# A change to a kernel

A Trainium2 kernel in Tile for eight cores. Each change is traced through the code before it is run; then its result is given, and at the end why.

## The reference

~~~python
import numpy as np
import jax
import jax.numpy as jnp
def _softmax(x, axis=-1):
    return jax.nn.softmax(x, axis=axis)
def _gelu(x):
    return jax.nn.gelu(x, approximate=True)
def _silu(x):
    return jax.nn.silu(x)
def _sigmoid(x):
    return jax.nn.sigmoid(x)
def _layernorm(x, axis=-1, eps=1e-05):
    m = jnp.mean(x, axis=axis, keepdims=True)
    v = jnp.var(x, axis=axis, keepdims=True)
    return (x - m) / jnp.sqrt(v + eps)
def _scatter_add(tgt, idx, src, axis=0):
    return tgt.at[idx].add(src)
def _segment_sum(src, seg, n):
    return jax.ops.segment_sum(src, seg, n)
kernel_name = 'mk_prb_d1_jaxref_r4_5a2ba7'
def setup_float32(seed: int=0):
    np.random.seed(seed)
    _w = jnp.asarray
    def _L0_attn_setup():
        import jax, jax.numpy as jnp
        import numpy as np
        DIM = 512
        N_HEADS = 16
        KV_RANK = 128
        NOPE = 128
        ROPE = 64
        VDIM = 128
        QK_HEAD = NOPE + ROPE
        THETA = 10000.0
        EPS = 1e-06
        SCALE = QK_HEAD ** (-0.5)
        NEG_INF = -1e+30
        def precompute_freqs(seq_len, head_dim, theta=THETA):
            freqs = 1.0 / theta ** (np.arange(0, head_dim, 2, dtype=np.float32) / head_dim)
            ang = np.outer(np.arange(seq_len, dtype=np.float32), freqs)
            return (jnp.asarray(np.cos(ang)), jnp.asarray(np.sin(ang)))
        def apply_rope(x, cos, sin):
            x2 = x.reshape(*x.shape[:-1], -1, 2)
            x0, x1 = (x2[..., 0], x2[..., 1])
            c = cos[None, :, None, :]
            s = sin[None, :, None, :]
            r0 = x0 * c - x1 * s
            r1 = x0 * s + x1 * c
            return jnp.stack([r0, r1], axis=-1).reshape(x.shape)
        def rmsnorm(x, w, eps=EPS):
            rms = jnp.sqrt(jnp.mean(x * x, axis=-1, keepdims=True) + eps)
            return x / rms * w
        key = jax.random.key(0)
        ks = jax.random.split(key, 5)
        B, S = (2, 512)
        sc = lambda n: 1.0 / np.sqrt(n)
        return {'x': jax.random.normal(ks[0], (B, S, DIM), jnp.float32), 'wq': jax.random.normal(ks[1], (N_HEADS * QK_HEAD, DIM), jnp.float32) * sc(DIM), 'wkv_a': jax.random.normal(ks[2], (KV_RANK + ROPE, DIM), jnp.float32) * sc(DIM), 'wkv_b': jax.random.normal(ks[3], (N_HEADS * (NOPE + VDIM), KV_RANK), jnp.float32) * sc(KV_RANK), 'wo': jax.random.normal(ks[4], (DIM, N_HEADS * VDIM), jnp.float32) * sc(N_HEADS * VDIM), 'kv_norm_w': jnp.ones((KV_RANK,), jnp.float32)}
    _L0_attn_in = _L0_attn_setup()
    def _L0_ffn_setup():
        import jax, jax.numpy as jnp
        import numpy as np
        B, S, D_IN, D_OUT = (4, 512, 512, 512)
        EPS = 1e-10
        key = jax.random.key(0)
        kx, kw, kb = jax.random.split(key, 3)
        x = jax.random.normal(kx, (B, S, D_IN), dtype=jnp.float32)
        weight = jax.random.normal(kw, (D_OUT, D_IN), dtype=jnp.float32) * 0.02
        bias = jax.random.normal(kb, (D_OUT,), dtype=jnp.float32) * 0.02
        return {'x': x, 'weight': weight, 'bias': bias}
    _L0_ffn_in = _L0_ffn_setup()
    _d = {'L0_attn_x': _L0_attn_in['x'], 'L0_attn_wq': _L0_attn_in['wq'], 'L0_attn_wkv_a': _L0_attn_in['wkv_a'], 'L0_attn_wkv_b': _L0_attn_in['wkv_b'], 'L0_attn_wo': _L0_attn_in['wo'], 'L0_attn_kv_norm_w': _L0_attn_in['kv_norm_w'], 'L0_ffn_weight': _L0_ffn_in['weight'], 'L0_ffn_bias': _L0_ffn_in['bias']}
    _x0 = _d['L0_attn_x']
    _d['L0_attn_x'] = jax.random.normal(jax.random.fold_in(jax.random.key(0), 1), (1, 2048, 512), dtype=_x0.dtype)
    del _x0
    return _d
def reference_float32(L0_attn_x, L0_attn_wq, L0_attn_wkv_a, L0_attn_wkv_b, L0_attn_wo, L0_attn_kv_norm_w, L0_ffn_weight, L0_ffn_bias):
    def _L0_attn_ref(x, wq, wkv_a, wkv_b, wo, kv_norm_w):
        import jax, jax.numpy as jnp
        import numpy as np
        DIM = 512
        N_HEADS = 16
        KV_RANK = 128
        NOPE = 128
        ROPE = 64
        VDIM = 128
        QK_HEAD = NOPE + ROPE
        THETA = 10000.0
        EPS = 1e-06
        SCALE = QK_HEAD ** (-0.5)
        NEG_INF = -1e+30
        def precompute_freqs(seq_len, head_dim, theta=THETA):
            freqs = 1.0 / theta ** (np.arange(0, head_dim, 2, dtype=np.float32) / head_dim)
            ang = np.outer(np.arange(seq_len, dtype=np.float32), freqs)
            return (jnp.asarray(np.cos(ang)), jnp.asarray(np.sin(ang)))
        def apply_rope(x, cos, sin):
            x2 = x.reshape(*x.shape[:-1], -1, 2)
            x0, x1 = (x2[..., 0], x2[..., 1])
            c = cos[None, :, None, :]
            s = sin[None, :, None, :]
            r0 = x0 * c - x1 * s
            r1 = x0 * s + x1 * c
            return jnp.stack([r0, r1], axis=-1).reshape(x.shape)
        def rmsnorm(x, w, eps=EPS):
            rms = jnp.sqrt(jnp.mean(x * x, axis=-1, keepdims=True) + eps)
            return x / rms * w
        B, S, _ = x.shape
        cos, sin = precompute_freqs(S, ROPE)
        q = (x @ wq.T).reshape(B, S, N_HEADS, QK_HEAD)
        q_nope, q_pe = (q[..., :NOPE], q[..., NOPE:])
        q_pe = apply_rope(q_pe, cos, sin)
        kv = x @ wkv_a.T
        kv_lat, k_pe = (kv[..., :KV_RANK], kv[..., KV_RANK:])
        k_pe = apply_rope(k_pe[:, :, None, :], cos, sin)[:, :, 0, :]
        wkv_b_h = wkv_b.reshape(N_HEADS, NOPE + VDIM, KV_RANK)
        q_lat = jnp.einsum('bshd,hdc->bshc', q_nope, wkv_b_h[:, :NOPE])
        kv_cache = rmsnorm(kv_lat, kv_norm_w)
        scores = (jnp.einsum('bshc,btc->bsht', q_lat, kv_cache) + jnp.einsum('bshr,btr->bsht', q_pe, k_pe)) * SCALE
        causal = jnp.tril(jnp.ones((S, S), bool))
        scores = jnp.where(causal[None, :, None, :], scores, NEG_INF)
        attn = jax.nn.softmax(scores, axis=-1)
        out_lat = jnp.einsum('bsht,btc->bshc', attn, kv_cache)
        out = jnp.einsum('bshc,hdc->bshd', out_lat, wkv_b_h[:, NOPE:])
        return out.reshape(B, S, N_HEADS * VDIM) @ wo.T
    def _L0_ffn_ref(x, weight, bias):
        import jax, jax.numpy as jnp
        import numpy as np
        B, S, D_IN, D_OUT = (4, 512, 512, 512)
        EPS = 1e-10
        scale = jnp.mean(jnp.abs(weight))
        w_t = jnp.clip(jnp.round(weight / (scale + EPS)), -1.0, 1.0)
        w_ste = weight + jax.lax.stop_gradient(w_t * scale - weight)
        return jnp.einsum('bsi,oi->bso', x, w_ste) + bias
    x = L0_attn_x
    xn = _layernorm(x, axis=-1)
    x = x + _L0_attn_ref(xn, L0_attn_wq, L0_attn_wkv_a, L0_attn_wkv_b, L0_attn_wo, L0_attn_kv_norm_w) + _L0_ffn_ref(xn, L0_ffn_weight, L0_ffn_bias)
    return x
_drawn_inputs = setup_float32
def setup_float32(seed=0):
    import zlib
    import numpy as np
    out = dict(_drawn_inputs(seed))
    spreads = {'L0_attn_kv_norm_w': (1.0, 0.2)}
    factors = {'L0_ffn_bias': 3.017}
    for name, (base, spread) in spreads.items():
        noise = np.random.default_rng([zlib.crc32(name.encode()), seed]).standard_normal(out[name].shape)
        drawn = base * np.exp(spread * noise) if base else spread * noise
        out[name] = jnp.asarray(drawn.astype(out[name].dtype))
    for name, factor in factors.items():
        out[name] = (out[name] * factor).astype(out[name].dtype)
    return out
def setup_inputs():
    return {k: jnp.asarray(v).astype(jnp.bfloat16) for k, v in setup_float32(0).items()}
def reference(**inputs):
    out = reference_float32(**{k: v.astype(jnp.float32) for k, v in inputs.items()})
    return jax.tree.map(lambda v: v.astype(jnp.bfloat16), out)
~~~

## The kernel

This version passes the check below.

~~~python
import numpy as np
import concourse.bass as bass
from concourse import mybir
from concourse.libnrt import PhysicalAddress
from concourse.replica_groups import get_dma_mask_from_physical, logical_to_physical_core_id
BF = mybir.dt.bfloat16
F32 = mybir.dt.float32
ALU = mybir.AluOpType
ACTF = mybir.ActivationFunctionType
AX = mybir.AxisListType
ET = mybir.EngineType
S, D, H = 2048, 512, 16
NOPE, ROPE, KV = 128, 64, 128
QKH = NOPE + ROPE
SCALE = float(QKH ** -0.5)
GROUPS = [list(range(8))]
def input_shard_spec():
    ax = ("core_a", "core_b", "hbm")
    return {"L0_attn_wo": (None, ax), "L0_attn_wq": (ax, None), "L0_attn_wkv_b": (ax, None)}
def _tables():
    bf = mybir.dt.np(BF)
    freqs = 1.0 / 10000.0 ** (np.arange(0, ROPE, 2, dtype=np.float32) / ROPE)
    ang = np.outer(np.arange(S, dtype=np.float32), freqs).astype(np.float32)
    cos, sin = np.cos(ang), np.sin(ang)
    c2 = np.repeat(cos, 2, axis=1)
    s2 = np.repeat(sin, 2, axis=1)
    s2[:, 0::2] *= -1.0
    cr = c2.reshape(256, 8, 64)
    sr = s2.reshape(256, 8, 64)
    qt = np.zeros((8, 128, 2, 256), np.float32)
    kt = np.zeros((8, 128, 2, 2, 64), np.float32)
    for r in range(8):
        for u in range(2):
            qt[r, 64 * u:64 * u + 64, 0] = cr[:, r].T
            qt[r, 64 * u:64 * u + 64, 1] = sr[:, r].T
        kt[r, :, 0] = cr[:, r].reshape(2, 128, 64).transpose(1, 0, 2)
        kt[r, :, 1] = sr[:, r].reshape(2, 128, 64).transpose(1, 0, 2)
    mask = np.zeros((8, 128, 16), np.float32)
    for r in range(8):
        for rr in range(8):
            for i in range(16):
                for ii in range(16):
                    mask[r, rr * 16 + i, ii] = 1.0 if (8 * i + rr) <= (8 * ii + r) else 0.0
    ident = np.eye(128, dtype=np.float32)
    perm = np.zeros((128, 128), np.float32)
    for p in range(128):
        perm[p, p ^ 1] = 1.0
    cst = np.concatenate([ident, perm], axis=1)
    pos = (8 * np.arange(128).reshape(8, 1, 16) + np.arange(8).reshape(1, 8, 1)).reshape(1024).astype(np.float32)
    own = (8 * np.arange(128).reshape(1, 128, 1) + np.arange(8).reshape(8, 1, 1)).astype(np.float32)
    return qt.astype(bf), kt, mask.astype(bf), cst.astype(bf), pos, own
def kernel(tc, ins, outs):
    with tc.manual_schedule():
        _kernel(tc, ins, outs)
def _kernel(tc, ins, outs):
    nc = tc.nc
    x, wq = ins["L0_attn_x"], ins["L0_attn_wq"]
    wkva, wkvb, wo = ins["L0_attn_wkv_a"], ins["L0_attn_wkv_b"], ins["L0_attn_wo"]
    kvw, fw, fb = ins["L0_attn_kv_norm_w"], ins["L0_ffn_weight"], ins["L0_ffn_bias"]
    out = outs[0]
    qt_np, kt_np, mask_np, cst_np, pos_np, own_np = _tables()
    qt_d = nc.inline_tensor(qt_np, name="qtab")
    kt_d = nc.inline_tensor(kt_np, name="ktab")
    mask_d = nc.inline_tensor(mask_np, name="masktab")
    cst_d = nc.inline_tensor(cst_np, name="csttab")
    pos_d = nc.inline_tensor(pos_np, name="postab")
    own_d = nc.inline_tensor(own_np, name="owntab")
    with tc.sbuf_pool(name="sb", bufs=1) as sb, tc.psum_pool(name="ps", bufs=1) as pp:
        def T(shape, dt, name, bufs=1):
            return sb.tile(shape, dt, name=name, tag=name, bufs=bufs)
        def PS(tag, shape, dt=F32):
            return pp.tile(shape, dt, name="ps_" + tag, tag=tag, bufs=2 if tag == "sc" else 1)
        cst = T([128, 256], BF, "cst")
        ident, perm = cst[:, 0:128], cst[:, 128:256]
        wbo = T([128, 2, 2, 128], BF, "wbo")
        wqn = T([128, 2, 512], BF, "wqn")
        wqp = T([128, 512], BF, "wqp")
        wa = T([128, 2, 512], BF, "wa")
        x_sb = T([128, 2, 512], BF, "x_sb")
        kt = T([128, 2, 2, 64], F32, "kt")
        qt = T([128, 2, 256], BF, "qt")
        mask = T([128, 16], BF, "mask")
        kvw_b = T([128, 128], BF, "kvw_b")
        wo_sb = T([128, 4, 256], BF, "wo_sb")
        fw_sb = T([128, 4, 512], BF, "fw_sb")
        fw_own = T([64, 512], BF, "fw_own")
        fb_b = T([128, 512], BF, "fb_b")
        wqv = wq[:, :].rearrange("(h e) i -> e h i", e=QKH)
        wbv = wkvb[:, :].rearrange("(h two d) k -> two d h k", h=2, two=2)
        nc.scalar.dma_start(out=wqn[:, 0], in_=wqv[0:128, 0])
        nc.scalar.dma_start(out=wbo[:, :, 0], in_=wbv[0])
        nc.scalar.dma_start(out=cst[:], in_=cst_d[:, :])
        pid = nc.sync.partition_id()
        xv = x[0].rearrange("(b p r) d -> r p b d", b=2, r=8)
        for b in range(2):
            nc.sync.dma_start(out=x_sb[:, b], in_=xv[bass.ds(pid, 1), :, b][0])
        nc.sync.dma_start(out=wqn[:, 1], in_=wqv[0:128, 1])
        nc.gpsimd.dma_start(out=wa[:, 0], in_=wkva[0:128, :])
        nc.gpsimd.dma_start(out=wa[0:64, 1], in_=wkva[128:192, :])
        nc.gpsimd.dma_start(out=wqp[0:64], in_=wqv[128:192, 0])
        nc.gpsimd.dma_start(out=wqp[64:128], in_=wqv[128:192, 1])
        nc.sync.dma_start(out=kt[:], in_=kt_d[:, :, :, :, :][bass.ds(pid, 1)][0])
        nc.sync.dma_start(out=kvw_b[:], in_=kvw[:].unsqueeze(0).to_broadcast([128, 128]))
        ones = T([128, 128], BF, "ones")
        onesf = T([128, 128], F32, "onesf")
        nc.vector.memset(ones[:], 1.0)
        nc.vector.memset(onesf[:], 1.0)
        warm = T([128, 2], F32, "warm")
        nc.scalar.activation(warm[:, 0:1], onesf[:, 0:1], ACTF.Sqrt)
        wp = [T([128, 8, 512], BF, "wp%d" % u) for u in range(2)]
        wqpT = T([128, 8, 512], BF, "wqpT")
        kall = T([128, 8, 512], BF, "kall")
        kvt4 = T([128, 2, 8, 128], BF, "kvt")
        kvt = kvt4[:].rearrange("p b j c -> p (b j) c")
        wov = T([128, 8, 1024], BF, "wov")
        wtT = T([128, 8, 256], BF, "wtT")
        ccm = tc.collective(replica_groups=GROUPS, shared_outs=[wp[0][:], wp[1][:], wqpT[:], kall[:], wov[:], wtT[:], kvt4[:]], sems=7)
        cc = ccm.__enter__()
        def bcast(k, dst, src):
            inc = cc.remote_dma_broadcast_einops(dst[:], src[:], remote_sem=cc.sems[k], repeat="R p f -> S p R f")
            return lambda: cc.wait_inc(cc.sems[k], inc, acquire=[dst[:]])
        wpm = [T([128, 512], BF, "wpm%d" % u) for u in range(2)]
        def spin(n):
            pw = PS("av", [128, 128])
            for k in range(n):
                nc.tensor.matmul(pw[:], ones[:], ones[:], start=True, stop=True)
        def absorb(u):
            pw = PS("sc", [128, 4, 128])
            for k in range(4):
                nc.tensor.matmul(pw[:, k], wqn[:, u, 128 * k:128 * k + 128], wbo[:, u, 0], start=True, stop=True)
            nc.scalar.copy(wpm[u][:], pw[:].rearrange("p k c -> p (k c)"))
        st = T([128, 2, 6], F32, "st")
        mv = T([128, 2, 2], F32, "mv")
        rstd = T([128, 2], F32, "rstd")
        xn = T([128, 2, 512], BF, "xn")
        xnT = T([128, 4, 256], BF, "xnT")
        waT = T([128, 4, 192], BF, "waT")
        wqpm = T([128, 512], BF, "wqpm")
        for b in range(2):
            nc.vector.bn_stats(out=st[:, b], in_=x_sb[:, b])
        for b in range(2):
            nc.vector.bn_aggr(out=mv[:, b], in_=st[:, b])
        nc.vector.tensor_single_scalar(rstd[:], mv[:, :, 1], 1e-5, ALU.add)
        spin(22)
        absorb(0)
        spin(14)
        w_wp0 = bcast(0, wp[0], wpm[0])
        nc.scalar.activation(rstd[:], rstd[:], ACTF.Sqrt)
        nc.vector.reciprocal(rstd[:], rstd[:])
        for b in range(2):
            nc.vector.tensor_scalar(xn[:, b], x_sb[:, b], mv[:, b, 0:1], rstd[:, b:b + 1], ALU.subtract, ALU.mult)
        pt = PS("y", [128, 4, 256], BF)
        for k in range(4):
            nc.tensor.transpose(pt[:, k, 0:128], wa[:, 0, 128 * k:128 * k + 128], ident)
            nc.tensor.transpose(pt[:, k, 128:192], wa[0:64, 1, 128 * k:128 * k + 128], ident[0:64, 0:64])
        nc.scalar.copy(waT[:], pt[:, :, 0:192])
        absorb(1)
        w_wp1 = bcast(1, wp[1], wpm[1])
        spin(4)
        for b in range(2):
            pt = PS("av", [128, 4, 128], BF) if b == 0 else PS("l", [128, 4, 128], BF)
            for k in range(4):
                nc.tensor.transpose(pt[:, k], xn[:, b, 128 * k:128 * k + 128], ident)
            if b == 0:
                nc.vector.tensor_copy(xnT[:, :, 0:128], pt[:])
            else:
                nc.scalar.copy(xnT[:, :, 128:256], pt[:])
        pt = PS("y", [128, 512], BF)
        for k in range(4):
            nc.tensor.transpose(pt[:, 128 * k:128 * k + 128], wqp[:, 128 * k:128 * k + 128], ident)
        nc.vector.tensor_copy(wqpm[:], pt[:])
        w_pe = bcast(2, wqpT, wqpm)
        kvp = PS("av", [128, 2, 512])
        for b in range(2):
            for k in range(4):
                nc.tensor.matmul(kvp[:, b, 0:192], xnT[:, k, 128 * b:128 * b + 128], waT[:, k], start=k == 0, stop=k == 3)
        ss = T([128, 2], F32, "ss")
        junk = T([128, 2048], F32, "junk")
        rr = T([128, 2], F32, "rr")
        kvn = T([128, 2, 128], BF, "kvn")
        kr1 = T([128, 2, 64], F32, "kr1")
        kr2 = T([128, 2, 64], F32, "kr2")
        kpe = T([128, 2, 2, 64], BF, "kpe")
        for b in range(2):
            nc.scalar.activation(junk[:, 0:128], kvp[:, b, 0:128], ACTF.Square, accum_out=ss[:, b:b + 1])
        kp = kvp[:, :, 128:192]
        kp2 = kp.rearrange("p b (k two) -> p b k two", two=2)
        kr2v = kr2[:].rearrange("p b (k two) -> p b k two", two=2)
        sv = kt[:, 1].rearrange("p b (k two) -> p b k two", two=2)
        nc.vector.tensor_tensor(kr1[:], kp, kt[:, 0], ALU.mult)
        nc.vector.tensor_scalar(rr[:], ss[:], 1.0 / 128.0, 1e-6, ALU.mult, ALU.add)
        nc.scalar.activation(rr[:], rr[:], ACTF.Sqrt)
        nc.scalar.activation(warm[:, 1:2], ss[:, 0:1], ACTF.Exp, scale=0.0)
        nc.vector.reciprocal(rr[:], rr[:])
        nc.vector.tensor_tensor(kr2v[:, :, :, 0], kp2[:, :, :, 1], sv[:, :, :, 0], ALU.mult)
        nc.vector.tensor_tensor(kr2v[:, :, :, 1], kp2[:, :, :, 0], sv[:, :, :, 1], ALU.mult)
        nc.vector.tensor_tensor(kpe[:], kr1[:].unsqueeze(2).to_broadcast([128, 2, 2, 64]), kr2[:].unsqueeze(2).to_broadcast([128, 2, 2, 64]), ALU.add)
        for b in range(2):
            nc.vector.scalar_tensor_tensor(kvn[:, b], kvp[:, b, 0:128], rr[:, b:b + 1], kvw_b[:], ALU.mult, ALU.mult)
        qT = T([128, 16, 256], BF, "qT")
        def qchunk(c4):
            pq = PS("sc", [128, 4, 256])
            for jj in range(4):
                u, p = divmod(4 * c4 + jj, 8)
                for k in range(4):
                    nc.tensor.matmul(pq[:, jj], wp[u][:, p, 128 * k:128 * k + 128], xnT[:, k], start=k == 0, stop=k == 3)
            nc.vector.tensor_copy(qT[:, 4 * c4:4 * c4 + 2], pq[:, 0:2])
            nc.scalar.copy(qT[:, 4 * c4 + 2:4 * c4 + 4], pq[:, 2:4])
        w_wp0()
        qchunk(0)
        qchunk(1)
        kmine = T([128, 512], BF, "kmine")
        pt = PS("l", [128, 4, 128], BF)
        for b in range(2):
            nc.tensor.transpose(pt[:, 2 + b], kpe[:, b].rearrange("p u e -> p (u e)"), ident)
        for b in range(2):
            nc.tensor.transpose(pt[:, b], kvn[:, b], ident)
        nc.vector.tensor_copy(kmine[:], pt[:].rearrange("p a t -> p (a t)"))
        w_k = bcast(3, kall, kmine)
        inc = 0
        for b in range(2):
            inc += cc.remote_dma_broadcast_einops(kvt4[:, b], kvn[:, b], remote_sem=cc.sems[6], repeat="R (j i) c -> S (R i) j c", sizes={"i": 16})
        w_wp1()
        w_pe()
        w_k()
        cc.wait_inc(cc.sems[6], inc, acquire=[kvt4[:]])
        nc.gpsimd.dma_start(out=wbo[:, :, 1], in_=wbv[1])
        nc.gpsimd.dma_start(out=wo_sb[:], in_=wo[:, :].rearrange("(b p) e -> p b e", p=128))
        nc.gpsimd.dma_start(out=fw_sb[:], in_=fw[:, :].rearrange("(b p) i -> p b i", p=128))
        nc.gpsimd.dma_start(out=fb_b[:], in_=fb[:].unsqueeze(0).to_broadcast([128, 512]))
        nc.sync.dma_start(out=qt[:], in_=qt_d[:, :, :, :][bass.ds(pid, 1)][0])
        nc.sync.dma_start(out=mask[:], in_=mask_d[:, :, :][bass.ds(pid, 1)][0])
        nc.sync.dma_start(out=fw_own[:], in_=fw[:, :].rearrange("(r o) i -> r o i", r=8)[bass.ds(pid, 1)][0])
        qchunk(2)
        qchunk(3)
        kT = T([128, 2, 16, 8, 16], BF, "kT")
        for a in range(2):
            for hj in range(2):
                src = kall[:, :, 256 * a + 128 * hj:256 * a + 128 * hj + 128].rearrange("c r (j i) -> c j r i", i=16)
                nc.vector.tensor_copy(kT[:, a, 8 * hj:8 * hj + 8], src)
        def kblk(a, j):
            return kT[:, a, j].rearrange("c r i -> c (r i)")
        qr = T([128, 8, 256], BF, "qr")
        qa = T([128, 8, 256], BF, "qa")
        qpe = T([128, 8, 256], BF, "qpe")
        half = {}
        def qpe_mm(c2, jjs, tag="sc"):
            if jjs[0] == 0:
                half[c2] = PS(tag, [128, 4, 256])
            for jj in jjs:
                for k in range(4):
                    nc.tensor.matmul(half[c2][:, jj], wqpT[:, 4 * c2 + jj, 128 * k:128 * k + 128], xnT[:, k], start=k == 0, stop=k == 3)
        def qpe_copy(c2):
            pq = half[c2]
            sl = slice(4 * c2, 4 * c2 + 4)
            if c2 == 0:
                nc.scalar.copy(qr[:, 0:2], pq[:, 0:2])
                nc.scalar.copy(qr[:, 2:4], pq[:, 2:4])
                for hf in range(2):
                    nc.gpsimd.tensor_tensor(qa[:, 2 * hf:2 * hf + 2], qr[:, 2 * hf:2 * hf + 2], qt[:, 0:1].to_broadcast([128, 2, 256]), ALU.mult)
            else:
                nc.scalar.copy(qr[:, sl], pq[:])
                nc.vector.tensor_tensor(qa[:, sl], qr[:, sl], qt[:, 0:1].to_broadcast([128, 4, 256]), ALU.mult)
        def qpe_rot(c2):
            pq2 = [PS("l", [128, 2, 256]), PS("y", [128, 2, 256])]
            sls = [slice(4 * c2 + 2 * hf, 4 * c2 + 2 * hf + 2) for hf in range(2)]
            for hf in range(2):
                nc.tensor.matmul(pq2[hf][:], perm, qr[:, sls[hf]], start=True, stop=True)
                nc.vector.tensor_tensor(qpe[:, sls[hf]], pq2[hf][:], qt[:, 1:2].to_broadcast([128, 2, 256]), ALU.mult)
            for hf in range(2):
                nc.vector.tensor_tensor(qpe[:, sls[hf]], qpe[:, sls[hf]], qa[:, sls[hf]], ALU.add)
        qsw = T([128, 4, 256], BF, "qsw")
        def qpe_swap(c2):
            src = qr[:, 4 * c2:4 * c2 + 4].rearrange("(e two) q s -> two e q s", two=2)
            dst = qsw[:].rearrange("(e two) q s -> two e q s", two=2)
            for t in range(2):
                nc.sync.dma_start(out=dst[t], in_=src[1 - t])
        def qpe_rot_swapped(c2):
            sl = slice(4 * c2, 4 * c2 + 4)
            nc.vector.tensor_tensor(qsw[:], qsw[:], qt[:, 1:2].to_broadcast([128, 4, 256]), ALU.mult)
            nc.vector.tensor_tensor(qpe[:, sl], qsw[:], qa[:, sl], ALU.add)
        qpe_mm(0, (0, 1, 2, 3))
        qpe_copy(0)
        qpe_mm(1, (0, 1), "av")
        qpe_rot(0)
        woT = T([128, 2, 512], BF, "woT")
        wvm = T([128, 1024], BF, "wvm")
        ab = T([128, 1], F32, "ab")
        scl = T([128, 3], F32, "scl")
        wneg = T([64, 512], BF, "wneg")
        wt = T([64, 512], BF, "wt")
        wtm = T([128, 256], BF, "wtm")
        xb = T([128, 2, 512], F32, "xb")
        fwf = fw_sb[:].rearrange("p b i -> p (b i)")
        pending = []
        def fill_woT():
            pt = PS("l", [128, 2, 512], BF)
            for hh in range(2):
                for b in range(4):
                    nc.tensor.transpose(pt[:, hh, 128 * b:128 * b + 128], wo_sb[:, b, 128 * hh:128 * hh + 128], ident)
            nc.scalar.copy(woT[:, 0], pt[:, 0])
            nc.vector.tensor_copy(woT[:, 1], pt[:, 1])
        def fill_wov(hh):
            pv = PS("l" if hh == 0 else "y", [128, 512])
            nc.tensor.matmul(pv[:], wbo[:, hh, 1], woT[:, hh], start=True, stop=True)
            nc.vector.tensor_copy(wvm[:, 512 * hh:512 * hh + 512], pv[:])
            if hh == 0:
                return
            pending.append(bcast(4, wov, wvm))
        def fill_abs():
            nc.vector.tensor_reduce(ab[:], fwf, AX.X, ALU.add, apply_absolute_value=True)
        def fill_scale():
            pb = PS("y", [128, 512])
            nc.tensor.matmul(pb[:, 0:1], onesf[:], ab[:], start=True, stop=True)
            nc.vector.tensor_single_scalar(scl[:, 0:1], pb[:, 0:1], 1.0 / (512 * 512), ALU.mult)
            nc.vector.tensor_scalar(scl[:, 1:2], scl[:, 0:1], 1e-10, 0.5, ALU.add, ALU.mult)
            nc.vector.tensor_single_scalar(scl[:, 2:3], scl[:, 1:2], -1.0, ALU.mult)
            nc.vector.tensor_scalar(wneg[:], fw_own[:], scl[0:64, 2:3], scl[0:64, 0:1], ALU.is_lt, ALU.mult)
        def fill_tern():
            nc.vector.tensor_scalar(wt[:], fw_own[:], scl[0:64, 1:2], scl[0:64, 0:1], ALU.is_gt, ALU.mult)
            nc.vector.tensor_tensor(wt[:], wt[:], wneg[:], ALU.subtract)
        def fill_wtT():
            pt = PS("l", [128, 4, 64], BF)
            for k in range(4):
                nc.tensor.transpose(pt[:, k], wt[:, 128 * k:128 * k + 128], ident[0:64, 0:64])
            nc.scalar.copy(wtm[:], pt[:].rearrange("p k o -> p (k o)"))
            pending.append(bcast(5, wtT, wtm))
            for b in range(2):
                nc.gpsimd.tensor_tensor(xb[:, b], x_sb[:, b], fb_b[:], ALU.add)
            for w in pending:
                w()
            ccm.__exit__(None, None, None)
        yfin = [T([128, 8, 256], BF, "yfin%d" % part) for part in range(2)]
        for part in range(2):
            nc.gpsimd.memset(yfin[part][:], 0.0)
        LOW, HIGH = 1e-20, 1e20
        lall = T([128, 4, 8], F32, "lall")
        ov = out[0].rearrange("(c p r) o -> c p r o", c=2, r=8)
        def attend(safe):
            units, slots = [], []
            for ch in (1, 0):
                for g in range(2):
                    un = dict(i=len(units), ch=ch, g=g)
                    units.append(un)
                    d = 8 * ch
                    groups = [(j,) for j in range(d + 1)] + [(d + 1, d + 7), (d + 2, d + 6), (d + 3, d + 5), (d + 4,)]
                    un["last"] = len(slots) + len(groups) - 1
                    for gi, js in enumerate(groups):
                        blks, off = [], 0
                        for j in js:
                            o = max(0, 16 * (j - d))
                            blks.append((j, o, 128 - o, off, j >= d))
                            off += 4 * (128 - o)
                        slots.append(dict(un=un, blks=blks, n=off, first=gi == 0, last=gi == len(groups) - 1))
            if safe:
                thr = T([128, 1], F32, "thr")
                pos = T([128, 1024], F32, "junk")
                madd = T([128, 16], F32, "madd")
                nc.sync.dma_start(out=thr[:], in_=own_d[:, :, :][bass.ds(pid, 1)][0])
                nc.sync.dma_start(out=pos[:], in_=pos_d[:].unsqueeze(0).to_broadcast([128, 1024]))
                nc.vector.tensor_scalar(pos[:], pos[:], thr[:, 0:1], -1e30, ALU.is_gt, ALU.mult)
                nc.vector.tensor_scalar(madd[:], mask[:], -1.0, 1e30, ALU.add, ALU.mult)
            def rowmax(un):
                a, nch = 128 * un["ch"], 2 * (un["ch"] + 1)
                mx = T([128, 8, 4], F32, "mx", bufs=2)
                for q in range(8):
                    u, p = q // 4, 4 * un["g"] + q % 4
                    hs = slice(64 * u, 64 * u + 64)
                    for c in range(nch):
                        ps = PS("l", [128, 512])
                        nc.tensor.matmul(ps[:], qT[:, 8 * u + p, a:a + 128], kT[:, 0, 4 * c:4 * c + 4].rearrange("c j r i -> c (j r i)"), start=True, stop=False)
                        nc.tensor.matmul(ps[:], qpe[hs, p, a:a + 128], kT[hs, 1, 4 * c:4 * c + 4].rearrange("c j r i -> c (j r i)"), start=False, stop=True)
                        d = c - (nch - 2)
                        if d >= 0:
                            nc.vector.tensor_tensor(ps[:], ps[:], pos[:, 512 * d:512 * d + 512], ALU.add)
                        nc.vector.tensor_reduce(mx[:, q, c:c + 1], ps[:], AX.X, ALU.max)
                m = T([128, 8], F32, "m", bufs=2)
                nc.vector.tensor_reduce(m[:], mx[:, :, 0:nch], AX.X, ALU.max)
                nc.vector.tensor_single_scalar(m[:], m[:], -1.0, ALU.mult)
                un["nm"] = T([128, 8, 128], BF, "nm", bufs=2)
                nc.vector.tensor_tensor(un["nm"][:], ident.unsqueeze(1).to_broadcast([128, 8, 128]), m[:].unsqueeze(2).to_broadcast([128, 8, 128]), ALU.mult)
            def nope(sl):
                un = sl["un"]
                g, a = un["g"], 128 * un["ch"]
                sc = PS("sc", [128, 2, 512])
                for j, o, w, off, diag in sl["blks"]:
                    for u in range(2):
                        dst = sc[:, u, off:off + 4 * w]
                        nc.tensor.matmul(dst, kblk(0, j), qT[:, 8 * u + 4 * g:8 * u + 4 * g + 4, a + o:a + 128], start=off == 0, stop=False, skip_group_check=True)
                        if safe:
                            nc.tensor.matmul(dst, ones[:], un["nm"][:, 4 * u:4 * u + 4, o:], start=False, stop=False, skip_group_check=True)
                sl["sc"] = sc
            def rope(sl):
                un = sl["un"]
                g, a = un["g"], 128 * un["ch"]
                for j, o, w, off, diag in sl["blks"]:
                    for u in range(2):
                        hs = slice(64 * u, 64 * u + 64)
                        nc.tensor.matmul(sl["sc"][:, u, off:off + 4 * w], kblk(1, j)[hs], qpe[hs, 4 * g:4 * g + 4, a + o:a + 128], start=False, stop=True, skip_group_check=True)
            def soft(sl):
                un, sc, n = sl["un"], sl["sc"], sl["n"]
                pt = T([128, 2, 512], BF, "pT", bufs=9)
                sl["p"] = pt
                def view(t, w, off):
                    return t[:, :, off:off + 4 * w].rearrange("p u (q s) -> p u q s", q=4)
                if safe:
                    for j, o, w, off, diag in sl["blks"]:
                        if diag:
                            v = view(sc, w, off)[:, :, :, 0:16]
                            for u in range(2):
                                nc.vector.tensor_tensor(v[:, u], v[:, u], madd[:].unsqueeze(1).to_broadcast([128, 4, 16]), ALU.add)
                nc.scalar.activation(pt[:, :, 0:n], sc[:, :, 0:n], ACTF.Exp, scale=SCALE)
                if sl["first"]:
                    un["acc"] = T([128, 2, 4, 128], BF, "acc", bufs=2)
                for j, o, w, off, diag in sl["blks"]:
                    v = view(pt, w, off)
                    if diag and not safe:
                        nc.vector.tensor_tensor(v[:, :, :, 0:16], v[:, :, :, 0:16], mask[:].unsqueeze(1).unsqueeze(1).to_broadcast([128, 2, 4, 16]), ALU.mult)
                for j, o, w, off, diag in sl["blks"]:
                    v = view(pt, w, off)
                    ac = un["acc"]
                    if j == 0:
                        nc.vector.tensor_copy(ac[:], v)
                    else:
                        nc.vector.tensor_tensor(ac[:, :, :, o:], ac[:, :, :, o:], v, ALU.add)
            def av(sl):
                un = sl["un"]
                if sl["first"]:
                    un["av"] = PS("av", [128, 2, 4, 128])
                for j, o, w, off, diag in sl["blks"]:
                    for u in range(2):
                        nc.tensor.matmul(un["av"][:, u, :, o:], kvt[:, j], sl["p"][:, u, off:off + 4 * w].rearrange("p (q s) -> p q s", q=4), start=j == 0, stop=sl["last"], skip_group_check=True)
                if sl["last"]:
                    un["ob"] = T([128, 2, 4, 128], BF, "ob", bufs=2)
                    if un["i"] < 3:
                        nc.scalar.copy(un["ob"][:], un["av"][:])
                    else:
                        for u in range(2):
                            nc.scalar.copy(un["ob"][:, u], un["av"][:, u])
            def norm1(un):
                i = un["i"]
                lp = PS("l", [128, 8])
                for q in range(8):
                    nc.tensor.matmul(lp[:, q:q + 1], un["acc"][:, q // 4, q % 4], ones[:, 0:1], start=True, stop=True)
                rc = T([128, 8], BF, "rc", bufs=2)
                with nc.allow_low_precision("the diagonal is bf16"):
                    nc.vector.reciprocal(rc[:], lp[:])
                nc.vector.tensor_copy(lall[:, i], lp[:])
                un["dg"] = T([128, 8, 128], BF, "dg", bufs=2)
                for u in range(2):
                    eng = nc.gpsimd if (i == 2 or i == 3 and u == 1) and not safe else nc.vector
                    eng.tensor_tensor(un["dg"][:, 4 * u:4 * u + 4], ident.unsqueeze(1).to_broadcast([128, 4, 128]),
                                            rc[:, 4 * u:4 * u + 4].unsqueeze(2).to_broadcast([128, 4, 128]), ALU.mult)
            def norm2(un, u, tag="l"):
                if u == 0:
                    un["on"] = T([128, 2, 4, 128], BF, "on", bufs=2)
                rp = PS(tag, [128, 512])
                nc.tensor.matmul(rp[:], ones[:], un["dg"][:, 4 * u:4 * u + 4].rearrange("p q s -> p (q s)"), start=True, stop=True)
                nc.vector.tensor_tensor(un["on"][:, u], un["ob"][:, u], rp[:].rearrange("p (q s) -> p q s", q=4), ALU.mult)
            ystate = {}
            started = set()
            def ymm(ch, part, lhs, rhs, stop=False):
                if ch == 1 and not ystate.get(ch):
                    ystate[ch] = [(PS("y", [128, 512]), 0, 512)]
                if ch == 0 and part not in ystate.setdefault(ch, {}):
                    ystate[ch][part] = (PS("sc" if part else "y", [128, 256]), 256 * part, 256)
                y, c, n = ystate[ch][part]
                nc.tensor.matmul(y[:], lhs, rhs(c, n), start=(ch, part) not in started, stop=stop)
                started.add((ch, part))
            def ffn(ch, part=0, ks=(0, 1, 2, 3)):
                for k in ks:
                    ymm(ch, part, xnT[:, k, 128 * ch:128 * ch + 128], lambda c, n: wtT[:, c // 64:(c + n) // 64, 64 * k:64 * k + 64])
            def oproj(un, us, parts=(0, 1), ps=(0, 1, 2, 3)):
                ch, g = un["ch"], un["g"]
                for part in parts if ch == 0 else (0,):
                    for u in us:
                        for pq_ in ps:
                            p = 4 * g + pq_
                            ymm(ch, part, un["on"][:, u, pq_], lambda c, n: wov[:, p, 512 * u + c:512 * u + c + n], stop=(g == 1 and u == 1 and pq_ == 3))
            def yadd(ch, part):
                y, c, n = ystate[ch][part]
                ym = T([128, n], BF, "ym%d" % n, bufs=2)
                nc.vector.tensor_tensor(ym[:], y[:], xb[:, ch, c:c + n], ALU.add)
                return ym
            def send(c2, k, dst, src):
                inc = c2.remote_dma_broadcast_einops(dst[:], src, remote_sem=c2.sems[k], repeat="R p f -> S p R f")
                return lambda: c2.wait_inc(c2.sems[k], inc, acquire=[dst[:]])
            def finish1():
                ym = yadd(1, 0)
                ya = T([128, 8, 512], BF, "ya512", bufs=1)
                with tc.collective(replica_groups=GROUPS, shared_outs=[ya[:]], sems=1) as c2:
                    send(c2, 0, ya, ym[:])()
                nc.sync.dma_start(out=ov[1], in_=ya[:])
            def flags():
                la = fa[:].rearrange("p r f -> p (r f)")
                fc = T([128, 256], F32, "fc")
                bad = T([128, 1], F32, "bad")
                nc.vector.tensor_scalar(fc[:], la, LOW, HIGH, ALU.max, ALU.min)
                nc.vector.tensor_tensor(fc[:], fc[:], la, ALU.not_equal)
                nc.vector.tensor_reduce(bad[:], fc[:], AX.X, ALU.max)
                return bad
            nit = len(slots) // 2
            fills, mid, post, late = {}, {}, {}, {}
            def at(d, i, f, *args):
                d.setdefault(i, []).append(lambda: f(*args))
            if not safe:
                at(mid, 0, fill_woT)
                at(post, 0, fill_abs)
                at(mid, 0, qpe_mm, 1, (2,))
                at(fills, 1, qpe_mm, 1, (3,))
                at(fills, 1, qpe_copy, 1)
                at(fills, 2, fill_wov, 0)
                at(fills, 4, fill_wov, 1)
                at(post, 2, fill_scale)
                at(post, 2, fill_tern)
                at(fills, 1, qpe_swap, 1)
                at(post, 4, qpe_rot_swapped, 1)
                at(fills, 5, fill_wtT)
            at(fills, 8, ffn, 1, 0, (0, 1, 2))
            at(fills, 14, ffn, 1, 0, (3,))
            at(fills, nit, ffn, 0, 1)
            for un in units[:3]:
                e = un["last"] // 2
                if un["i"] == 2:
                    post.setdefault(e + 1, []).insert(0, lambda un=un: norm1(un))
                else:
                    at(post, e + 1, norm1, un)
                at(mid, e + 2, norm2, un, 0)
                at(fills, e + 3, norm2, un, 1)
                if un["i"] == 0:
                    at(fills, e + 3, oproj, un, (0,), (0,), (0, 1, 2))
                    at(fills, e + 4, oproj, un, (0,), (0,), (3,))
                    at(fills, e + 4, oproj, un, (1,), (0,), (0,))
                    at(fills, e + 5, oproj, un, (1,), (0,), (1, 2))
                    at(fills, e + 6, oproj, un, (1,), (0,), (3,))
                if un["i"] == 1:
                    at(fills, e + 3, oproj, un, (0,))
                    at(post, e + 4, oproj, un, (1,))
                if un["i"] == 1:
                    at(post, e + 4, finish1)
            at(mid, nit - 1, ffn, 0, 0)
            backlog, taken = [], 0
            for i in range(nit + 1):
                cur = slots[2 * i:2 * i + 2] if i < nit else []
                if safe:
                    for sl in cur:
                        if sl["first"]:
                            rowmax(sl["un"])
                if i >= 2:
                    early = 1 if i == 6 else 0
                    backlog += slots[taken:2 * i - 2 + early]
                    taken = 2 * i - 2 + early
                done, stop = 0, False
                while backlog and (done < 3 or i >= nit):
                    if i < nit and done and backlog[0]["first"]:
                        break
                    av(backlog.pop(0))
                    done += 1
                for f in fills.pop(i, []):
                    f()
                for sl in cur:
                    nope(sl)
                for f in mid.pop(i, []):
                    f()
                for sl in cur:
                    rope(sl)
                for f in post.pop(i, []):
                    f()
                for sl in cur:
                    soft(sl)
                for f in late.pop(i, []):
                    f()
            un, pre = units[3], units[2]
            rest = backlog + slots[-2:]
            for sl in rest[:-1]:
                av(sl)
            oproj(pre, (0,), (0,))
            av(rest[-1])
            norm1(un)
            oproj(pre, (0,), (1,))
            oproj(pre, (1,), (0,))
            norm2(un, 0, "sc")
            norm2(un, 1, "av")
            oproj(pre, (1,), (1,))
            if not safe:
                fm = lall[:].rearrange("p a b -> p (a b)")
                fa = T([128, 8, 32], F32, "fa")
                fr = T([128, 1], F32, "fr")
            ya = yfin if not safe else [T([128, 8, 256], BF, "yfin%d" % part) for part in range(2)]
            bufs = [ya[0][:], ya[1][:]] + ([] if safe else [fa[:]])
            with tc.collective(replica_groups=GROUPS, shared_outs=bufs, sems=len(bufs)) as c2:
                waits, yms = [], []
                if not safe:
                    waits.append(send(c2, 2, fa, fm))
                for part in range(2):
                    oproj(un, (0, 1), (part,))
                    yms.append(yadd(0, part))
                    if safe:
                        waits.append(send(c2, part, ya[part], yms[part][:]))
                    else:
                        nc.scalar.copy(ya[part][:, 0], yms[part][:])
                if not safe:
                    for arm in tc.SwitchCoreId([ET.Pool]):
                        node = arm.node_id_4
                        rank, first = arm.logical % 8, arm.logical - arm.logical % 8
                        phys = [logical_to_physical_core_id(first + r, node) for r in range(8)]
                        masks = [get_dma_mask_from_physical(phys[r], phys[0]) for r in range(8)]
                        if rank == 0:
                            c2.wait_entry_barrier(synchronizes=[])
                            for part in range(2):
                                c2.wait_inc(c2.sems[part], sum(bin(m).count("1") for m in masks[1:]), acquire=[ya[part][:]])
                        else:
                            to = PhysicalAddress.from_phys(phys[0], node_id=node)
                            for part in range(2):
                                c2.remote_dma(ya[part][:, rank], yms[part][:], remote_sem=c2.sems[part],
                                              pid=to.pnc, routing_id=to.rid, dma_engine_mask=masks[rank])
                for w in waits:
                    w()
            for part in range(2):
                (nc.sync, nc.scalar)[part].dma_start(out=ov[0][:, :, 256 * part:256 * part + 256], in_=ya[part][:])
            if safe:
                return None
            bad = flags()
            fp = PS("l", [128, 8])
            nc.tensor.matmul(fp[:, 0:1], onesf[:], bad[:], start=True, stop=True)
            nc.vector.tensor_copy(fr[:], fp[:, 0:1])
            return fr
        FORCE = False
        fr = attend(False)
        if FORCE:
            nc.vector.memset(fr[:], 1.0)
        flag = nc.values_load(fr[0:1, 0:1].bitcast(mybir.dt.int32))
        with tc.If(flag != 0, preferred_fallthrough_block=False):
            attend(True)
~~~

## The check

Each version is built for the chip and then run in the instruction-level simulator with its race detector on. The run must end, and the outputs must be finite and agree with the reference within bounds. A version can fail by a data race, a semaphore race, a deadlock, NaN or inf, wrong values, a read of memory that it has not written, or a refusal by the build. The simulator fills memory that was never written with NaN and refuses most reads of bytes that still belong to an earlier tile. Tile gives a tile its slot at its first write; tiles of one tag take their slots in the order in which the code first writes them, while other ready work may be reordered; a deadlock over slots is found when the kernel is built.

## Change 1, to the kernel above

~~~diff
--- before.py
+++ after.py
@@ -106,7 +106,7 @@
         nc.vector.memset(ones[:], 1.0)
         nc.vector.memset(onesf[:], 1.0)
         warm = T([128, 2], F32, "warm")
-        nc.scalar.activation(warm[:, 0:1], onesf[:, 0:1], ACTF.Sqrt)
+        nc.scalar.activation(warm[:, 0:1], onesf[:, 0:1], ACTF.Exp, scale=0.0)
         wp = [T([128, 8, 512], BF, "wp%d" % u) for u in range(2)]
         wqpT = T([128, 8, 512], BF, "wqpT")
         kall = T([128, 8, 512], BF, "kall")
@@ -130,6 +130,8 @@
                 nc.tensor.matmul(pw[:, k], wqn[:, u, 128 * k:128 * k + 128], wbo[:, u, 0], start=True, stop=True)
             nc.scalar.copy(wpm[u][:], pw[:].rearrange("p k c -> p (k c)"))
         st = T([128, 2, 6], F32, "st")
+        mhalf = T([128, 2], F32, "mhalf")
+        nc.vector.memset(mhalf[:], -0.5)
         mv = T([128, 2, 2], F32, "mv")
         rstd = T([128, 2], F32, "rstd")
         xn = T([128, 2, 512], BF, "xn")
@@ -145,8 +147,6 @@
         absorb(0)
         spin(14)
         w_wp0 = bcast(0, wp[0], wpm[0])
-        nc.scalar.activation(rstd[:], rstd[:], ACTF.Sqrt)
-        nc.vector.reciprocal(rstd[:], rstd[:])
         for b in range(2):
             nc.vector.tensor_scalar(xn[:, b], x_sb[:, b], mv[:, b, 0:1], rstd[:, b:b + 1], ALU.subtract, ALU.mult)
         pt = PS("y", [128, 4, 256], BF)
@@ -189,9 +189,7 @@
         sv = kt[:, 1].rearrange("p b (k two) -> p b k two", two=2)
         nc.vector.tensor_tensor(kr1[:], kp, kt[:, 0], ALU.mult)
         nc.vector.tensor_scalar(rr[:], ss[:], 1.0 / 128.0, 1e-6, ALU.mult, ALU.add)
-        nc.scalar.activation(rr[:], rr[:], ACTF.Sqrt)
-        nc.scalar.activation(warm[:, 1:2], ss[:, 0:1], ACTF.Exp, scale=0.0)
-        nc.vector.reciprocal(rr[:], rr[:])
+        nc.gpsimd.tensor_tensor(rr[:], rr[:], mhalf[:], ALU.pow)
         nc.vector.tensor_tensor(kr2v[:, :, :, 0], kp2[:, :, :, 1], sv[:, :, :, 0], ALU.mult)
         nc.vector.tensor_tensor(kr2v[:, :, :, 1], kp2[:, :, :, 0], sv[:, :, :, 1], ALU.mult)
         nc.vector.tensor_tensor(kpe[:], kr1[:].unsqueeze(2).to_broadcast([128, 2, 2, 64]), kr2[:].unsqueeze(2).to_broadcast([128, 2, 2, 64]), ALU.add)
@@ -592,8 +590,12 @@
                 waits, yms = [], []
                 if not safe:
                     waits.append(send(c2, 2, fa, fm))
+                oproj(un, (0,), (0,))
+                oproj(un, (0,), (1,), (0, 1))
                 for part in range(2):
-                    oproj(un, (0, 1), (part,))
+                    if part == 1:
+                        oproj(un, (0,), (1,), (2, 3))
+                    oproj(un, (1,), (part,))
                     yms.append(yadd(0, part))
                     if safe:
                         waits.append(send(c2, part, ya[part], yms[part][:]))
~~~

### Trace

1. Hunks, in order.
- Hunk 1: `warm[:, 0:1]` is now written by `Exp` with `scale=0.0` instead of `Sqrt`, reading `onesf`.
- Hunk 2: new SBUF tile `mhalf` [128, 2] F32, filled with -0.5 on the vector engine.
- Hunk 3: the `Sqrt` and `reciprocal` on `rstd` are deleted, and nothing is added.
- Hunk 4: the `Sqrt`, the second `warm` activation and the `reciprocal` on `rr` give way to one `gpsimd.tensor_tensor(rr, rr, mhalf, ALU.pow)`.
- Hunk 5: the last `oproj(un, (0, 1), (part,))` is split into u=0 and u=1 pieces, issued in another order; PSUM tags "y" and "sc", state `ystate[0]`.

2. Hunk 1. Does anything read `warm`? No printed line reads either column; they are scratch outputs for loading a table. `onesf` is memset to 1.0 two lines earlier, so the operand is written. Column 1 is now never written and never read. The Trainium skill's ScalarE page says a switch of table set costs a load, and that the compiler back end puts a load before each activation that needs one. `Square` and `Exp` remain, and no `Sqrt` is left, so this hunk only alters which table is loaded first.

3. Hunk 2. `mhalf` takes 8 bytes of data per partition, padded, so growth is small. Its only writer is the memset, and its only reader is the pow on `rr`. The reader names `mhalf[:]` in full, shape [128, 2], equal to `rr`. No partial write is left over.

4. Hunk 3. Who now turns the variance into 1/sqrt? The writers of `rstd`, listed in the new code:
- `nc.vector.tensor_single_scalar(rstd[:], mv[:, :, 1], 1e-5, ALU.add)` gives var + 1e-5.
- `Sqrt` in place: deleted.
- `reciprocal` in place: deleted.
- A pow on `rstd`: absent. The hunk offsets agree: old line 130 sits at new 130, two lines are added, and old 145 sits at new 147. So the text between hunks 2 and 3, where a pow could have stood, is unchanged and printed: `bn_stats`, `bn_aggr`, the add, `spin(22)`, `absorb(0)`, `spin(14)`, `w_wp0 = bcast(...)`.

The reader is `tensor_scalar(xn[:, b], x_sb[:, b], mv[:, b, 0:1], rstd[:, b:b + 1], ALU.subtract, ALU.mult)`. It computes (x - mean) * (var + 1e-5), where the reference has (x - mean) / sqrt(var + 1e-5). This is certain on every schedule.

5. How large is that error? `L0_attn_x` is drawn standard normal, with 512 entries a row. A row variance is 1 + d with d of standard deviation about sqrt(2/512) = 0.0625. The right factor is about 1 - d/2, the computed one 1 + d, so `xn` is off by a relative 1.5 d: about 9 percent for a typical row. Among 2048 rows, d reaches about 0.2, an error near 30 percent.

6. Does a later step cancel it? For the latent K the RMS normalisation `kvn` does, since it divides the row factor out again. `kpe`, both query parts and the FFN do not. The FFN is linear in `xn`: `ymm` multiplies `xnT` by `wtT`. With ternary weights of about 0.016, some 69 percent nonzero, over 512 inputs, its output has standard deviation near 0.3. The error is then about 0.03 on a typical element, and 0.1 to 0.3 on the worst ones, against an output of standard deviation near 1. Overall that is roughly 2.5 to 3 percent of the output's norm, well above bf16 rounding of about 0.4 percent or less. Scores also shift by about 9 percent, which disturbs early rows where attention output is not averaged down. The numerical bound is not printed, so some doubt stays about whether this exceeds it.

7. Could it become NaN or inf? The factor stays between roughly 0.7 and 1.3. Scores stay near unit spread, exponentials stay finite, and the flags with `LOW`, `HIGH` stay 0, so the safe branch is not taken. The values are finite.

8. Hunk 4. `rr` holds ss/128 + 1e-6, positive, fp32 in SBUF; `mhalf` is fp32 in SBUF. The Trainium skill bars GpSimd from PSUM only, and neither operand lies there. The power -0.5 gives 1/sqrt(mean square + eps), as the reference asks. Vector writes `rr`, GpSimd rewrites it, and vector reads it in the `kvn` `scalar_tensor_tensor`; these are tracked tile accesses, so Tile puts in the waits. Whether `pow` is an accepted operation there the Trainium skill does not say, which leaves a small chance of a refusal.

9. Hunk 5. Is any product lost or repeated? By signature `oproj(un, us, parts, ps)`: part 0 gets u=0 p 0..3, then u=1 p 0..3; part 1 gets u=0 p 0,1, then, on the second trip, u=0 p 2,3, then u=1 p 0..3. Each part receives 8 products, as before. `stop` is true only at g=1, u=1, pq_=3, which is still the last one of each part. `start` was spent earlier, by `ffn(0, ...)`, through the `started` set.

10. Do the interleaved groups disturb each other's written bits? Part 0 lives in tag "y" and part 1 in tag "sc", hence in different banks. The Trainium skill's PSUM page says a first matmul clears bits in its own bank, and no start occurs here in any case. The part 1 tile was first written by the FFN at `nit`. `norm2(un, 0, "sc")` takes the other "sc" slot of two, as before, and is issued before this hunk. `un["on"][:, 0]` is written by that `norm2` before the first moved `oproj` reads it.

11. Semaphores: sends 0, 1 and 2 keep their increments and waits. The moved matmuls stand after the send of `fm` and touch none of its bytes. The safe branch takes the same split, with its own `started` and `ystate`.

12. Weighing: the deleted normalisation of `rstd` is certain, finite and large beside bf16 noise. A refusal of `pow` on GpSimd would be met earlier, but no line supports it. The forecast is wrong values, from `xn` being scaled by the variance instead of by its inverse root.

Verdict before the run: it gives wrong values (chance of passing: 6 in 100).

### Result

The version gave wrong values.

~~~text
AssertionError: relative error 3.458715e-02 > 2e-2
assert 0.034587150554974695 < 0.02
~~~

## Trying a fix

Step 4 found this fault: with `Sqrt` and `reciprocal` gone, `rstd` keeps the variance plus 1e-5 when `xn` is formed. The message's 3.458715e-02 is the relative error and 2e-2 the bound, close to step 6's estimate. A repair must raise `rstd` to -0.5 before that read, with `mhalf` as for `rr`.

~~~diff
--- before.py
+++ after.py
@@ -144,4 +144,5 @@
             nc.vector.bn_aggr(out=mv[:, b], in_=st[:, b])
         nc.vector.tensor_single_scalar(rstd[:], mv[:, :, 1], 1e-5, ALU.add)
+        nc.gpsimd.tensor_tensor(rstd[:], rstd[:], mhalf[:], ALU.pow)
         spin(22)
         absorb(0)
~~~

The added `pow` gives `xn` the factor 1/sqrt(var + 1e-5) that the reference has. The same instruction on `rr`, with the same shape and dtype, already built and ran, so a refusal is unlikely. `mhalf` is filled before it, no tile is added, and Tile orders the vector write, the GpSimd rewrite and the vector reads. What remains is a second numerical fault hidden under the first, in the `rr` line or the split `oproj`, and both look right. Chance of passing: 94 in 100.

The patched version passed the check.

The run confirms that one `pow` on `rstd` brings the values within the bound. The patch cures the fault and undoes nothing of the change; the patched version was not run on a chip. `rr` already had its `pow`, so no other place needs mending. Hunk 5 passed only together with the rest and is not proven alone.

## Why change 1 failed

The rule comes from the reference: `_layernorm` divides by `jnp.sqrt(v + eps)`, so `rstd` has to hold the inverse root when `xn` is formed. Before the change, the `Sqrt` and `reciprocal` on `rstd` supplied it. A chip would be harmed too: the missing operations are plain arithmetic, independent of schedule.

The trace in hindsight. The forecast was right, and by the real cause: step 4 decided it by listing the writers of `rstd` and finding nothing after the add.

Step 6's "roughly 2.5 to 3 percent of the output's norm" is too low: the message gives 3.46 percent. The FFN term alone recounts to an error of about 0.028 per element, or 2.7 percent of the output's norm, and the attention errors were left out of the sum. Its "Scores also shift by about 9 percent" fits the latent part; the rope part carries the row factors of both the query and `kpe`. How the total divides between FFN and attention was not run.

The results settle two doubts: the bound is 2e-2, and the build accepts `pow` on GpSimd, since the failing run reached the comparison and the patched version, with two such lines, passed. Step 7's claim that the safe branch is not taken was not tested by itself.

To carry over. When a change replaces a square root and reciprocal by a power in several places, list for each statistic every write left before its reader, and check that the replacement was added at each place where the old pair was removed.
